# Layernormed LSH-weighted attention and gated feed-forward with residuals, per batch

A Trainium2 kernel in Tile, and a series of changes to it. Each change is traced through the code, then its result is given.

The kernel walks 1024 slots, one for each batch, head and 128-row query tile. In each slot TensorE writes a score tile into one of three `ps_s` buffers, and VectorE multiplies it by a bucket coefficient into a logit tile of `lpool` while taking the row maximum. Generators run by `Threads` place the rest between the slots: `prep`, `softmax`, `attend`, `residual`, `ffn` and `finish`, each advancing when its slot count, its credit and one of five PSUM bank names allow. Queries go through DRAM as three BF16 parts, which `gather` loads into `ql` and `qr` one head group ahead. Tracked tile dependencies supply the semaphores, and the code under `tc.manual_schedule()` sets the instruction order.

## The reference

~~~python
import numpy as np
import jax
import jax.numpy as jnp
def _softmax(x, axis=-1):
    return jax.nn.softmax(x, axis=axis)
def _gelu(x):
    return jax.nn.gelu(x, approximate=True)
def _silu(x):
    return jax.nn.silu(x)
def _sigmoid(x):
    return jax.nn.sigmoid(x)
def _layernorm(x, axis=-1, eps=1e-05):
    m = jnp.mean(x, axis=axis, keepdims=True)
    v = jnp.var(x, axis=axis, keepdims=True)
    return (x - m) / jnp.sqrt(v + eps)
def _scatter_add(tgt, idx, src, axis=0):
    return tgt.at[idx].add(src)
def _segment_sum(src, seg, n):
    return jax.ops.segment_sum(src, seg, n)
kernel_name = 'mk_sandwich_d1_jaxref_r8_681cf9'
def setup_inputs(seed: int=0):
    np.random.seed(seed)
    _w = jnp.asarray
    def _L0_attn_setup():
        import jax, jax.numpy as jnp
        import numpy as np
        H = 16
        NB = 64
        NH = 6
        key = jax.random.key(seed)
        k = jax.random.split(key, 6)
        E = 128
        B, S = (2, 256)
        return {'x': jax.random.normal(k[0], (B, S, E), jnp.float32), 'Wq': jax.random.normal(k[1], (E, E), jnp.float32) * E ** (-0.5), 'bq': jax.random.normal(k[2], (E,), jnp.float32) * 0.02, 'Wv': jax.random.normal(k[3], (E, E), jnp.float32) * E ** (-0.5), 'bv': jax.random.normal(k[4], (E,), jnp.float32) * 0.02, 'hyperplanes': jax.random.normal(k[5], (E // H + 1, NH), jnp.float32)}
    _L0_attn_in = _L0_attn_setup()
    def _L0_ffn_setup():
        import jax, jax.numpy as jnp
        import numpy as np
        D_IN, D_HID = (128, 512)
        def _ternary(key, shape):
            return jax.random.randint(key, shape, -1, 2).astype(jnp.float32)
        def _tlin(x, w, s):
            return jnp.einsum('bsi,oi->bso', x, w) * s
        key = jax.random.key(seed)
        ks = jax.random.split(key, 12)
        inv = lambda fan: 1.0 / np.sqrt(fan).astype(np.float32)
        return {'x': jax.random.normal(ks[0], (4, 256, D_IN), dtype=jnp.float32), 'w1_w': _ternary(ks[1], (D_HID, D_IN)), 'w1_s': jax.random.uniform(ks[2], (D_HID,), dtype=jnp.float32) * inv(D_IN), 'w2_w': _ternary(ks[3], (D_HID, D_IN)), 'w2_s': jax.random.uniform(ks[4], (D_HID,), dtype=jnp.float32) * inv(D_IN), 'h1_w': _ternary(ks[5], (D_HID, D_HID)), 'h1_s': jax.random.uniform(ks[6], (D_HID,), dtype=jnp.float32) * inv(D_HID), 'h2_w': _ternary(ks[7], (D_HID, D_HID)), 'h2_s': jax.random.uniform(ks[8], (D_HID,), dtype=jnp.float32) * inv(D_HID), 'w3_w': _ternary(ks[9], (D_IN, D_HID)), 'w3_s': jax.random.uniform(ks[10], (D_IN,), dtype=jnp.float32) * inv(D_HID)}
    _L0_ffn_in = _L0_ffn_setup()
    _d = {'L0_attn_x': _L0_attn_in['x'], 'L0_attn_Wq': _L0_attn_in['Wq'], 'L0_attn_bq': _L0_attn_in['bq'], 'L0_attn_Wv': _L0_attn_in['Wv'], 'L0_attn_bv': _L0_attn_in['bv'], 'L0_attn_hyperplanes': _L0_attn_in['hyperplanes'], 'L0_ffn_w1_w': _L0_ffn_in['w1_w'], 'L0_ffn_w1_s': _L0_ffn_in['w1_s'], 'L0_ffn_w2_w': _L0_ffn_in['w2_w'], 'L0_ffn_w2_s': _L0_ffn_in['w2_s'], 'L0_ffn_h1_w': _L0_ffn_in['h1_w'], 'L0_ffn_h1_s': _L0_ffn_in['h1_s'], 'L0_ffn_h2_w': _L0_ffn_in['h2_w'], 'L0_ffn_h2_s': _L0_ffn_in['h2_s'], 'L0_ffn_w3_w': _L0_ffn_in['w3_w'], 'L0_ffn_w3_s': _L0_ffn_in['w3_s']}
    _x0 = _d['L0_attn_x']
    _d['L0_attn_x'] = jax.random.normal(jax.random.fold_in(jax.random.key(seed), 1), (16, 512, 128), dtype=_x0.dtype)
    del _x0
    return _d
def reference(L0_attn_x, L0_attn_Wq, L0_attn_bq, L0_attn_Wv, L0_attn_bv, L0_attn_hyperplanes, L0_ffn_w1_w, L0_ffn_w1_s, L0_ffn_w2_w, L0_ffn_w2_s, L0_ffn_h1_w, L0_ffn_h1_s, L0_ffn_h2_w, L0_ffn_h2_s, L0_ffn_w3_w, L0_ffn_w3_s):
    def _L0_attn_ref(x, Wq, bq, Wv, bv, hyperplanes):
        import jax, jax.numpy as jnp
        import numpy as np
        H = 16
        NB = 64
        NH = 6
        B, S, E = x.shape
        Dh = E // H
        q = (x @ Wq.T + bq).reshape(B, S, H, Dh)
        v = (x @ Wv.T + bv).reshape(B, S, H, Dh)
        qa = jnp.concatenate([q, jnp.ones((B, S, H, 1), q.dtype)], axis=-1)
        proj = jnp.einsum('bshe,en->bshn', qa, hyperplanes)
        bits = (proj >= 0).astype(jnp.int32)
        buckets = jnp.einsum('bshn,n->bsh', bits, 2 ** jnp.arange(NH, dtype=jnp.int32))
        b_hs = buckets.transpose(0, 2, 1)
        q = q.transpose(0, 2, 1, 3)
        v = v.transpose(0, 2, 1, 3)
        scores = jnp.einsum('bhsd,bhtd->bhst', q, q) / jnp.sqrt(jnp.float32(E))
        same = (b_hs[:, :, :, None] == b_hs[:, :, None, :]).astype(scores.dtype)
        coeff = NB - 2 + same
        attn = jax.nn.softmax(scores * coeff, axis=-1)
        out = jnp.einsum('bhst,bhtd->bhsd', attn, v)
        return out.transpose(0, 2, 1, 3).reshape(B, S, E)
    def _L0_ffn_ref(x, w1_w, w1_s, w2_w, w2_s, h1_w, h1_s, h2_w, h2_s, w3_w, w3_s):
        import jax, jax.numpy as jnp
        import numpy as np
        D_IN, D_HID = (128, 512)
        def _ternary(key, shape):
            return jax.random.randint(key, shape, -1, 2).astype(jnp.float32)
        def _tlin(x, w, s):
            return jnp.einsum('bsi,oi->bso', x, w) * s
        h = jax.nn.silu(_tlin(x, w1_w, w1_s)) * _tlin(x, w2_w, w2_s)
        h = jax.nn.gelu(_tlin(h, h1_w, h1_s), approximate=False)
        h = jax.nn.gelu(_tlin(h, h2_w, h2_s), approximate=False)
        return _tlin(h, w3_w, w3_s)
    x = L0_attn_x
    x = x + _layernorm(_L0_attn_ref(_layernorm(x, axis=-1), L0_attn_Wq, L0_attn_bq, L0_attn_Wv, L0_attn_bv, L0_attn_hyperplanes), axis=-1)
    x = x + _layernorm(_L0_ffn_ref(_layernorm(x, axis=-1), L0_ffn_w1_w, L0_ffn_w1_s, L0_ffn_w2_w, L0_ffn_w2_s, L0_ffn_h1_w, L0_ffn_h1_s, L0_ffn_h2_w, L0_ffn_h2_s, L0_ffn_w3_w, L0_ffn_w3_s), axis=-1)
    return x
_drawn_inputs = setup_inputs
def setup_inputs(seed=0):
    import zlib
    import numpy as np
    out = dict(_drawn_inputs(seed))
    spreads = {}
    factors = {'L0_attn_bv': 3.199}
    for name, (base, spread) in spreads.items():
        noise = np.random.default_rng([zlib.crc32(name.encode()), seed]).standard_normal(out[name].shape)
        drawn = base * np.exp(spread * noise) if base else spread * noise
        out[name] = jnp.asarray(drawn.astype(out[name].dtype))
    for name, factor in factors.items():
        out[name] = (out[name] * factor).astype(out[name].dtype)
    return out
~~~

## The kernel

This version passes the check below.

~~~python
import math
from contextlib import ExitStack
import concourse.bass as bass
import concourse.tile as tile
from concourse import mybir
from concourse.bass import ts
from concourse.masks import make_identity
from concourse._compat import with_exitstack
F32 = mybir.dt.float32
BF16 = mybir.dt.bfloat16
AF = mybir.ActivationFunctionType
ALU = mybir.AluOpType
AX = mybir.AxisListType
PSUM = bass.MemoryType.PSUM
DRAM = bass.MemoryType.DRAM
P = 128
EPS = 1e-5
NBKT = 64
class Threads:
    def __init__(self, banks):
        self.banks = list(banks)
        self.all = []
        self.slot = 0
        self.credit = 0.0
    def spawn(self, gen, prio):
        self.all.append([prio, len(self.all), gen, None, None])
        self.all.sort(key=lambda t: (t[0], t[1]))
    def free(self, name):
        assert name not in self.banks
        self.banks.append(name)
    def _step(self, t, value=None):
        try:
            t[3] = t[2].send(value)
        except StopIteration:
            self.all.remove(t)
            return False
        if isinstance(t[3], (int, float)):
            t[3] = ("at", self.slot + t[3])
        return True
    def run(self, credit, cap=1.2):
        self.credit = min(self.credit + credit, cap if credit < 100 else credit)
        for t in list(self.all):
            alive = True
            while alive:
                want = t[3]
                if want is None:
                    alive = self._step(t)
                elif callable(want):
                    if not want():
                        break
                    alive = self._step(t)
                elif want[0] == "at":
                    if self.slot < want[1]:
                        break
                    alive = self._step(t)
                else:
                    if self.credit <= 0 or (want[0] == "bank" and not self.banks):
                        break
                    self.credit -= want[1]
                    alive = self._step(
                        t, self.banks.pop(0) if want[0] == "bank" else None
                    )
        self.slot += 1
@with_exitstack
def tile_lsh_attention_ffn(
    ctx: ExitStack,
    tc: tile.TileContext,
    x: bass.AP,
    wq_t: bass.AP,
    bq: bass.AP,
    wv_t: bass.AP,
    bv: bass.AP,
    hyper: bass.AP,
    w1_t: bass.AP,
    w1_s: bass.AP,
    w2_t: bass.AP,
    w2_s: bass.AP,
    h1_t: bass.AP,
    h1_s: bass.AP,
    h2_t: bass.AP,
    h2_s: bass.AP,
    w3_t: bass.AP,
    w3_s: bass.AP,
    out: bass.AP,
):
    nc = tc.nc
    B, S, E = x.shape
    NH = hyper.shape[1]
    DH = hyper.shape[0] - 1
    H = E // DH
    HID = w1_t.shape[1]
    NT = S // P
    NC = HID // P
    GH = 4
    NG = H // GH
    Q = P // GH
    DA = DH + 1
    NP = 3
    KS = NP * NP * DH
    BR, BC, BP = 3, 172, 174
    SCALE = 1.0 / math.sqrt(E)
    PAIR = 2
    SLOTS = H * NT
    N = B * SLOTS
    const = ctx.enter_context(tc.tile_pool(name="const", bufs=1))
    p1 = ctx.enter_context(tc.tile_pool(name="p1", bufs=1))
    p2 = ctx.enter_context(tc.tile_pool(name="p2", bufs=2))
    lpool = ctx.enter_context(tc.tile_pool(name="lpool", bufs=10))
    ps_s = ctx.enter_context(tc.tile_pool(name="ps_s", bufs=3, space=PSUM))
    ps_b = ctx.enter_context(tc.tile_pool(name="ps_b", bufs=1, space=PSUM))
    dram = ctx.enter_context(tc.tile_pool(name="dram", bufs=2, space=DRAM))
    th = Threads(["b0", "b1", "b2", "b3", "b4"])
    def bank(tag, name):
        return ps_b.tile([P, 512], F32, tag=tag, name=name)
    def load_x(b, what):
        xt = p2.tile([P, NT, E], F32, tag=f"xt{what}", name=f"xt{what}_{b}", bufs=1)
        nc.sync.dma_start(out=xt, in_=x[b].rearrange("(p t) e -> p t e", t=NT))
        return xt
    xt0 = load_x(0, "a")
    wq_sb = const.tile([E, E], F32, name="wq_sb")
    nc.scalar.dma_start(out=wq_sb, in_=wq_t)
    wv_sb = const.tile([E, E], F32, name="wv_sb")
    nc.scalar.dma_start(out=wv_sb, in_=wv_t)
    bv_sb = const.tile([P, E], F32, name="bv_sb")
    nc.scalar.dma_start(out=bv_sb, in_=bv.partition_broadcast(P))
    bq_sb = const.tile([E, 1], F32, name="bq_sb")
    nc.sync.dma_start(out=bq_sb, in_=bq.unsqueeze(1), allow_slow_non_contiguous=True)
    hyp = const.tile([E, NH], F32, name="hyp")
    nc.sync.dma_start(out=hyp, in_=hyper[0:DH].unsqueeze(0).to_broadcast([H, DH, NH]))
    hb_sb = const.tile([H * NH, 1], F32, name="hb_sb")
    nc.sync.dma_start(
        out=hb_sb,
        in_=hyper[DH].unsqueeze(0).unsqueeze(2).to_broadcast([H, NH, 1]),
        allow_slow_non_contiguous=True,
    )
    ident = const.tile([P, P], F32, name="ident")
    make_identity(nc, ident)
    mhalf = const.tile([P, NT], F32, name="mhalf")
    nc.gpsimd.memset(mhalf, -0.5)
    eps = const.tile([P, 1], F32, name="eps")
    nc.gpsimd.memset(eps, EPS)
    warm = const.tile([P, 1], F32, name="warm")
    nc.scalar.activation(warm, eps, AF.Exp)
    block = const.tile([E, H], F32, name="block")
    nc.vector.reduce_sum(
        block, ident.rearrange("r (h d) -> r h d", d=DH), axis=AX.X
    )
    hp_sb = const.tile([E, H, NH], F32, name="hp_sb")
    nc.vector.tensor_tensor(
        hp_sb,
        hyp.unsqueeze(1).to_broadcast([E, H, NH]),
        block.unsqueeze(2).to_broadcast([E, H, NH]),
        op=ALU.mult,
    )
    pwf = const.tile([H * NH, H], F32, name="pwf")
    nc.vector.memset(pwf, 0.0)
    idh = ident[0 : H * NH, 0 : H * NH].rearrange("r (h n) -> r h n", n=NH)
    for n in range(NH):
        nc.vector.scalar_tensor_tensor(
            pwf, idh[:, :, n], float(2**n), pwf, op0=ALU.mult, op1=ALU.add
        )
    pw = const.tile([H * NH, H], BF16, name="pw")
    nc.vector.tensor_copy(pw, pwf)
    VC = (H - 1) * DA + Q
    vaugs = []
    for i in range(2):
        va = const.tile([P, NT, VC], F32, name=f"vaug{i}")
        nc.vector.memset(va, 0.0)
        nc.vector.memset(
            va[:, :, 0 : H * DA].rearrange("p t (h d) -> p t h d", d=DA)[:, :, :, DH], 1.0
        )
        vaugs.append(va)
    bkts = []
    for i in range(2):
        bk = const.tile([H, BR, BP], BF16, name=f"bkt{i}")
        nc.vector.memset(bk, 0.0)
        bkts.append(bk)
    w_sb = {}
    def load_ffn():
        def load_w(src, nk, n, name):
            t = const.tile([P, nk, n], F32, name=name)
            nc.scalar.dma_start(out=t, in_=src.rearrange("(c p) o -> p c o", p=P))
            w_sb[name] = t
        def load_s(src, name):
            t = const.tile([P, NC], F32, name=name)
            nc.scalar.dma_start(
                out=t, in_=src.rearrange("(c p) -> p c", p=P), allow_slow_non_contiguous=True
            )
            w_sb[name] = t
        load_w(w1_t, 1, HID, "w1")
        load_w(w2_t, 1, HID, "w2")
        load_s(w1_s, "w1s")
        load_s(w2_s, "w2s")
        load_w(h1_t, NC, HID, "h1")
        load_s(h1_s, "h1s")
        load_w(h2_t, NC, HID, "h2")
        load_s(h2_s, "h2s")
        load_w(w3_t, NC, E, "w3")
        t = const.tile([P, E], F32, name="w3s")
        nc.scalar.dma_start(out=t, in_=w3_s.partition_broadcast(P))
        w_sb["w3s"] = t
    def norm(src, dst, hold, name):
        q = "r" if name[0] in "of" else name[0]
        st = p2.tile([P, NT, nc.vector.BN_STATS_DIM], F32, tag=f"st{q}", name=f"st_{name}")
        mv = hold[:, 0 : NT * nc.vector.BN_AGGR_DIM].rearrange("p (t m) -> p t m", t=NT)
        for t in range(NT):
            nc.vector.bn_stats(st[:, t, :], src[:, t, :])
            if t % 2:
                yield 1
        for t in range(NT):
            nc.vector.bn_aggr(mv[:, t, :], st[:, t, :])
        yield 1
        ve = p2.tile([P, NT], F32, tag=f"ve{q}", name=f"ve_{name}")
        rs = p2.tile([P, NT], F32, tag=f"rs{q}", name=f"rs_{name}")
        nm = p2.tile([P, NT], F32, tag=f"nm{q}", name=f"nm_{name}")
        nc.scalar.activation(ve, mv[:, :, 1], AF.Identity, bias=eps)
        nc.gpsimd.tensor_tensor(rs, ve, mhalf, op=ALU.pow)
        yield 5
        for t in range(NT):
            nc.vector.tensor_scalar(
                nm[:, t : t + 1],
                mv[:, t, 0:1],
                rs[:, t : t + 1],
                -1.0,
                op0=ALU.mult,
                op1=ALU.mult,
            )
        yield 1
        for t in range(NT):
            nc.scalar.activation(
                dst(t),
                src[:, t, :],
                AF.Identity,
                bias=nm[:, t : t + 1],
                scale=rs[:, t : t + 1],
            )
            if t == 1:
                yield 1
        yield 1
    def norm_transposed(src, name):
        xn = p1.tile([P, NT, E], F32, tag=f"xn{name[0]}", name=f"xn_{name}")
        k = yield ("bank", 0.0)
        tp = bank(k, f"tp_{name}")
        yield from norm(src, lambda t: xn[:, t, :], tp, name)
        yield ("pe", 0.7)
        for t in range(NT):
            nc.tensor.transpose(tp[:, ts(t, P)], xn[:, t, :], ident)
        yield 1
        xnt = p2.tile([P, S], F32, tag=f"xnt{name[0]}", name=f"xnt_{name}", bufs=1)
        nc.scalar.copy(xnt, tp)
        th.free(k)
        yield 1
        return xnt
    qds, bkds, bjs = {}, {}, {}
    done = {"av": -1, "x1": -1, "ffn": -1, "prep": -1}
    def prep(b, xt):
        xnt = yield from norm_transposed(xt, f"a{b}")
        k = yield ("bank", 0.87)
        qp = bank(k, f"qp_{b}")
        nc.tensor.matmul(qp, lhsT=wq_sb, rhs=xnt, start=True, stop=True)
        yield 1
        qs = p1.tile([E, S], F32, tag="qs", name=f"qs_{b}")
        nc.scalar.activation(qs, qp, AF.Identity, bias=bq_sb)
        qparts = [
            p1.tile([E, S], BF16, tag=f"q{i}", name=f"q{i}_{b}") for i in range(NP)
        ]
        nc.scalar.activation(qparts[0], qp, AF.Identity, bias=bq_sb)
        qd = dram.tile([NP, DH, H, S], BF16, tag="qd", name=f"qd_{b}")
        nc.sync.dma_start(out=qd[0].rearrange("d h s -> h d s"), in_=qparts[0])
        yield 1
        nc.vector.scalar_tensor_tensor(
            qp, qp, bq_sb, qparts[0], op0=ALU.add, op1=ALU.subtract
        )
        kp = yield ("bank", 0.87)
        pp = bank(kp, f"pp_{b}")
        nc.tensor.matmul(
            pp[0 : H * NH, :],
            lhsT=hp_sb.rearrange("e h n -> e (h n)"),
            rhs=qs,
            start=True,
            stop=True,
        )
        nc.scalar.copy(qparts[1], qp)
        yield 1
        bits = p1.tile([H * NH, S], BF16, tag="bits", name=f"bits_{b}")
        nc.vector.tensor_scalar(
            bits, pp[0 : H * NH, :], hb_sb, 0.0, op0=ALU.add, op1=ALU.is_ge
        )
        th.free(kp)
        yield 1
        nc.vector.tensor_tensor(qparts[2], qp, qparts[1], op=ALU.subtract)
        th.free(k)
        for i in range(1, NP):
            nc.sync.dma_start(out=qd[i].rearrange("d h s -> h d s"), in_=qparts[i])
        qds[b] = qd
        k = yield ("bank", 0.4)
        kp = yield ("bank", 0.4)
        bjp = bank(k, f"bjp_{b}")
        for t in range(NT):
            nc.tensor.matmul(
                bjp[:, ts(t, H)], lhsT=bits[:, ts(t, P)], rhs=pw, start=True, stop=True
            )
        bkp = bank(kp, f"bkp_{b}")
        nc.tensor.matmul(bkp[0:H, :], lhsT=pw, rhs=bits, start=True, stop=True)
        yield 1
        bj = p2.tile([P, NT * H], F32, tag="bj", name=f"bj_{b}")
        nc.vector.tensor_copy(bj, bjp[:, 0 : NT * H])
        bjs[b] = bj
        th.free(k)
        bk = bkts[b % 2]
        nc.scalar.copy(
            bk[:, 0 : BR - 1, 0:BC],
            bkp[0:H, 0 : (BR - 1) * BC].rearrange("h (r c) -> h r c", c=BC),
        )
        nc.scalar.copy(bk[:, BR - 1, 0 : S - (BR - 1) * BC], bkp[0:H, (BR - 1) * BC : S])
        th.free(kp)
        bkd = dram.tile([H, BR * BP], BF16, tag="bkd", name=f"bkd_{b}")
        nc.sync.dma_start(out=bkd, in_=bk.rearrange("h r c -> h (r c)"))
        bkds[b] = bkd
        done["prep"] = b
        yield lambda: done["av"] >= b - 2
        k = yield ("bank", 0.87)
        vp = bank(k, f"vp_{b}")
        for t in range(NT):
            nc.tensor.matmul(
                vp[:, ts(t, E)], lhsT=xnt[:, ts(t, P)], rhs=wv_sb, start=True, stop=True
            )
        yield 1
        nc.vector.tensor_tensor(
            vaugs[b % 2][:, :, 0 : H * DA].rearrange("p t (h d) -> p t h d", d=DA)[
                :, :, :, 0:DH
            ],
            vp.rearrange("p (t h d) -> p t h d", t=NT, d=DH),
            bv_sb.rearrange("p (h d) -> p h d", d=DH)
            .unsqueeze(1)
            .to_broadcast([P, NT, H, DH]),
            op=ALU.add,
        )
        th.free(k)
    groups = {}
    def gather(b, g):
        n = f"{b}_{g}"
        ql = p2.tile([KS, GH, S], BF16, tag="ql", name=f"ql_{n}")
        qr = p2.tile([KS, GH, S], BF16, tag="qr", name=f"qr_{n}")
        bb = p2.tile([P, GH, BR * BP], BF16, tag="bb", name=f"bb_{n}")
        src = qds[b][:, :, g * GH : (g + 1) * GH, :].rearrange("i d k s -> i d (k s)")
        nc.sync.dma_start(
            out=qr.rearrange("r k s -> r (k s)"),
            in_=src.rearrange("j d s -> (j d) s")
            .unsqueeze(0)
            .to_broadcast([NP, NP * DH, GH * S]),
        )
        for i in range(NP):
            nc.sync.dma_start(
                out=ql[i * NP * DH : (i + 1) * NP * DH].rearrange("r k s -> r (k s)"),
                in_=src[i].unsqueeze(0).to_broadcast([NP, DH, GH * S]),
            )
        nc.sync.dma_start(
            out=bb,
            in_=bkds[b][g * GH : (g + 1) * GH, :].partition_broadcast(P),
        )
        groups[b, g] = (ql, qr, bb)
    sps, cos, ls, mxs = {}, {}, {}, {}
    def where(i):
        j, t = divmod(i, NT)
        b, h = divmod(j, H)
        return b, h, t
    def scores(i):
        b, h, t = where(i)
        ql, qr, _ = groups[b, h // GH]
        k = h % GH
        sp = ps_s.tile([P, S], F32, tag="sp", name=f"sp_{i}")
        nc.tensor.matmul(
            sp, lhsT=ql[:, k, ts(t, P)], rhs=qr[:, k, :], start=True, stop=True
        )
        sps[i] = sp
    def coeff(i):
        b, h, t = where(i)
        bb = groups[b, h // GH][2]
        c = t * H + h
        co = p2.tile([P, BR * BC], BF16, tag="co", name=f"co_{i}", bufs=4)
        nc.vector.tensor_scalar(
            co,
            bb[:, h % GH, :].rearrange("p (r c) -> p r c", c=BP)[:, :, 0:BC],
            bjs[b][:, c : c + 1],
            float(NBKT - 2),
            op0=ALU.is_equal,
            op1=ALU.add,
        )
        cos[i] = co
    def logits(i):
        j, t = divmod(i, NT)
        if t == 0:
            assert len(ls) < 10
            ls[j] = lpool.tile([P, NT, S], F32, tag="l", name=f"l_{j}")
        if i % (PAIR * NT) == 0:
            mxs[j // PAIR] = p2.tile(
                [P, PAIR * NT], F32, tag="mx", name=f"mx_{j // PAIR}", bufs=3
            )
        r = i % (PAIR * NT)
        nc.vector.tensor_tensor_reduce(
            out=ls[j][:, t, :],
            in0=cos.pop(i)[:, 0:S],
            in1=sps.pop(i),
            scale=1.0,
            scalar=-3.0e38,
            op0=ALU.mult,
            op1=ALU.max,
            accum_out=mxs[j // PAIR][:, r : r + 1],
        )
    exps = [0]
    def softmax(m):
        NR = PAIR * NT
        yield 1
        k = yield ("bank", 0.1)
        mp = bank(k, f"mp_{m}")
        nc.tensor.transpose(mp[0:NR, 0:P], mxs.pop(m), ident)
        mr = p2.tile([NR, P], F32, tag="mr", name=f"mr_{m}")
        nc.scalar.copy(mr, mp[0:NR, 0:P])
        th.free(k)
        md = dram.tile([NR, P], F32, tag="md", name=f"md_{m}")
        nc.sync.dma_start(out=md, in_=mr)
        mb = p2.tile([P, PAIR, S], F32, tag="mb", name=f"mb_{m}", bufs=3)
        nc.sync.dma_start(
            out=mb.rearrange("p k s -> p (k s)"),
            in_=md.rearrange("r p -> (r p)").partition_broadcast(P),
        )
        yield 5
        for k in range(PAIR):
            j = m * PAIR + k
            nc.gpsimd.tensor_tensor(
                ls[j],
                ls[j],
                mb[:, k : k + 1, :].to_broadcast([P, NT, S]),
                op=ALU.subtract,
            )
            if k:
                nc.scalar.activation(ls[j - 1], ls[j - 1], AF.Exp, scale=SCALE)
            yield 5
        nc.scalar.activation(ls[j], ls[j], AF.Exp, scale=SCALE)
        yield 2
        if m % 2:
            yield from attend(m // 2)
    o_tiles = {}
    def attend(gg):
        b, g = divmod(gg, NG)
        n = f"{b}_{g}"
        va = vaugs[b % 2]
        kb = yield ("bank", 0.9)
        av = bank(kb, f"av_{n}")
        for t in range(NT):
            if t:
                yield ("pe", 0.9)
            for k in range(GH):
                c = (g * GH + k) * DA
                nc.tensor.matmul(
                    av[k * Q : (k + 1) * Q, :],
                    lhsT=va[:, t, c : c + Q],
                    rhs=ls[gg * GH + k][:, t, :],
                    start=(t == 0),
                    stop=(t == NT - 1),
                )
        for k in range(GH):
            ls.pop(gg * GH + k)
        if g == NG - 1:
            done["av"] = b
        yield 1
        avs = p1.tile([P, S], F32, tag="avs", name=f"avs_{n}")
        nc.scalar.copy(avs, av)
        th.free(kb)
        yield 1
        kb = yield ("bank", 0.7)
        op = bank(kb, f"op_{n}")
        for t in range(NT):
            nc.tensor.transpose(op[:, ts(t, P)], avs[:, ts(t, P)], ident)
        yield 1
        if g == 0:
            o_tiles[b] = p2.tile([P, NT, E], F32, tag="o", name=f"o_{b}")
        ov = op.rearrange("p (t k q) -> p t k q", t=NT, k=GH)
        rd = p2.tile([P, NT, GH], F32, tag="rd", name=f"rd_{n}")
        nc.vector.reciprocal(rd, ov[:, :, :, DH])
        nc.vector.tensor_tensor(
            o_tiles[b].rearrange("p t (g k d) -> p t g k d", g=NG, k=GH)[:, :, g],
            ov[:, :, :, 0:DH],
            rd.unsqueeze(3).to_broadcast([P, NT, GH, DH]),
            op=ALU.mult,
        )
        th.free(kb)
        if g == NG - 1:
            th.spawn(residual(b), 0)
    def residual(b):
        o = o_tiles.pop(b)
        xt = load_x(b, "r")
        kb = yield ("bank", 0.0)
        yb = bank(kb, f"yb_{b}")
        ybt = yb.rearrange("p (t e) -> p t e", t=NT)
        yield from norm(o, lambda t: ybt[:, t, :], yb, f"o{b}")
        x1 = p2.tile([P, NT, E], F32, tag="x1", name=f"x1_{b}")
        nc.vector.tensor_tensor(x1, ybt, xt, op=ALU.add)
        th.free(kb)
        yield 1
        xnt = yield from norm_transposed(x1, f"f{b}")
        th.spawn(ffn(b, x1, xnt), 2)
    def ffn(b, x1, xnt):
        yield lambda: done["ffn"] >= b - 1
        h = p2.tile([P, NC, S], F32, tag="h", name=f"h_{b}_0")
        def gate(c, which):
            kb = yield ("bank", 0.87)
            gp = bank(kb, f"{which}_{b}_{c}")
            nc.tensor.matmul(
                gp, lhsT=w_sb[which][:, 0, ts(c, P)], rhs=xnt, start=True, stop=True
            )
            return kb, gp
        for c0 in range(0, NC, 2):
            g1 = []
            for c in (c0, c0 + 1):
                g1.append((yield from gate(c, "w1")))
            g2 = yield from gate(c0, "w2")
            acts = []
            for c, (kb, gp) in zip((c0, c0 + 1), g1):
                a = p2.tile([P, S], F32, tag="a", name=f"a_{b}_{c}")
                nc.scalar.activation(a, gp, AF.Silu, scale=w_sb["w1s"][:, c : c + 1])
                th.free(kb)
                acts.append(a)
            for c, a in zip((c0, c0 + 1), acts):
                if c > c0:
                    g2 = yield from gate(c, "w2")
                yield 1
                kb, gp = g2
                nc.vector.scalar_tensor_tensor(
                    h[:, c, :], gp, w_sb["w2s"][:, c : c + 1], a, op0=ALU.mult, op1=ALU.mult
                )
                th.free(kb)
        for layer in (1, 2):
            w, s = w_sb[f"h{layer}"], w_sb[f"h{layer}s"]
            hin = h
            h = p2.tile([P, NC, S], F32, tag="h", name=f"h_{b}_{layer}")
            for c0 in range(0, NC, 2):
                got = []
                for c in (c0, c0 + 1):
                    kb = yield ("bank", 0.87)
                    hp = bank(kb, f"hp_{b}_{layer}_{c}")
                    for i in range(NC):
                        if i:
                            yield ("pe", 0.87)
                        nc.tensor.matmul(
                            hp,
                            lhsT=w[:, i, ts(c, P)],
                            rhs=hin[:, i, :],
                            start=(i == 0),
                            stop=(i == NC - 1),
                        )
                    got.append((kb, hp))
                for c, (kb, hp) in zip((c0, c0 + 1), got):
                    nc.scalar.activation(h[:, c, :], hp, AF.Gelu, scale=s[:, c : c + 1])
                    th.free(kb)
        kb = yield ("bank", 0.9)
        yp = bank(kb, f"yp_{b}")
        for t in range(NT):
            if t:
                yield ("pe", 0.9)
            for i in range(NC):
                nc.tensor.matmul(
                    yp[:, ts(t, E)],
                    lhsT=h[:, i, ts(t, P)],
                    rhs=w_sb["w3"][:, i, :],
                    start=(i == 0),
                    stop=(i == NC - 1),
                )
        done["ffn"] = b
        yield 1
        th.spawn(finish(b, x1, kb, yp), 0)
    def finish(b, x1, kb, yp):
        y = p1.tile([P, NT, E], F32, tag="y", name=f"y_{b}")
        nc.vector.tensor_tensor(
            y,
            yp.rearrange("p (t e) -> p t e", t=NT),
            w_sb["w3s"].unsqueeze(1).to_broadcast([P, NT, E]),
            op=ALU.mult,
        )
        th.free(kb)
        yield 1
        kb = yield ("bank", 0.0)
        yb = bank(kb, f"yn_{b}")
        ybt = yb.rearrange("p (t e) -> p t e", t=NT)
        yield from norm(y, lambda t: ybt[:, t, :], yb, f"y{b}")
        z = p1.tile([P, NT, E], F32, tag="z", name=f"z_{b}")
        nc.vector.tensor_tensor(z, ybt, x1, op=ALU.add)
        th.free(kb)
        nc.sync.dma_start(out=out[b].rearrange("(p t) e -> p t e", t=NT), in_=z)
    AHEAD = 2
    CREDIT = 1.1
    with tc.manual_schedule():
        th.spawn(prep(0, xt0), 1)
        while done["prep"] < 0:
            th.run(100.0)
        gather(0, 0)
        xt1 = load_x(1, "a")
        load_ffn()
        th.run(100.0)
        for i in range(AHEAD):
            scores(i)
        coeff(0)
        for i in range(N):
            b, r = divmod(i, SLOTS)
            if r == 0 and b + 1 < B:
                th.spawn(prep(b + 1, xt1), 1)
            if r == SLOTS // 2 and b + 2 < B:
                xt1 = load_x(b + 2, "a")
            if i % (GH * NT) == 0 and i + GH * NT < N:
                nb, nr = divmod(i + GH * NT, SLOTS)
                assert done["prep"] >= nb
                gather(nb, nr // (GH * NT))
            if i and i % (PAIR * NT) == 0:
                th.spawn(softmax(i // (PAIR * NT) - 1), 0)
            if i + AHEAD < N:
                scores(i + AHEAD)
            if i + 1 < N:
                coeff(i + 1)
            logits(i)
            th.run(CREDIT)
        th.spawn(softmax(N // (PAIR * NT) - 1), 0)
        while th.all:
            th.run(CREDIT)
_INS = [
    ("L0_attn_x", False),
    ("L0_attn_Wq", True),
    ("L0_attn_bq", False),
    ("L0_attn_Wv", True),
    ("L0_attn_bv", False),
    ("L0_attn_hyperplanes", False),
    ("L0_ffn_w1_w", True),
    ("L0_ffn_w1_s", False),
    ("L0_ffn_w2_w", True),
    ("L0_ffn_w2_s", False),
    ("L0_ffn_h1_w", True),
    ("L0_ffn_h1_s", False),
    ("L0_ffn_h2_w", True),
    ("L0_ffn_h2_s", False),
    ("L0_ffn_w3_w", True),
    ("L0_ffn_w3_s", False),
]
_OUT = ((16, 512, 128), "float32")
def kernel(**inputs):
    import numpy as _np
    import concourse.bacc as _bacc
    import concourse.tile as _tile
    from concourse import mybir as _mybir
    from concourse.bass_utils import run_bass_kernel_spmd as _run
    nc = _bacc.Bacc("TRN2", target_bir_lowering=False, num_devices=1)
    arrays, args = {}, []
    for name, turned in _INS:
        a = _np.asarray(inputs[name])
        a = _np.ascontiguousarray(a.T if turned else a)
        arrays[f"in_{name}_dram"] = a
        args.append(
            nc.dram_tensor(
                f"in_{name}_dram", a.shape, _mybir.dt.from_np(a.dtype), kind="ExternalInput"
            ).ap()
        )
    shape, dtype = _OUT
    args.append(
        nc.dram_tensor(
            "out_0_dram", shape, _mybir.dt.from_np(_np.dtype(dtype)), kind="ExternalOutput"
        ).ap()
    )
    with _tile.TileContext(nc) as tc:
        tile_lsh_attention_ffn(tc, *args)
    r = _run(nc, [arrays], core_ids=[0])
    return r.results[0]["out_0_dram"]
~~~

## The check

Each version is built for the chip and then run in the instruction-level simulator with its race detector on. The run must end, and the outputs must be finite and agree with the reference within bounds. A version can fail by a data race (a PSUM bank conflict among them), a semaphore race, a deadlock, NaN or inf, wrong values, a read of memory that it has not written, or a refusal by the build. The simulator fills memory that was never written with NaN and refuses most reads of bytes that still belong to an earlier tile. Tile gives a tile its slot at its first write; tiles of one tag take their slots in the order in which the code first writes them, while other ready work may be reordered; a deadlock over slots is found when the kernel is built.

## Change 1, to the kernel above

~~~diff
--- before.py
+++ after.py
@@ -113,7 +113,7 @@
     def bank(tag, name):
         return ps_b.tile([P, 512], F32, tag=tag, name=name)
     def load_x(b, what):
-        xt = p2.tile([P, NT, E], F32, tag=f"xt{what}", name=f"xt{what}_{b}", bufs=1)
+        xt = p2.tile([P, NT, E], F32, tag=f"xt{what}", name=f"xt{what}_{b}", bufs=2 if what == "a" else 1)
         nc.sync.dma_start(out=xt, in_=x[b].rearrange("(p t) e -> p t e", t=NT))
         return xt
     xt0 = load_x(0, "a")
@@ -265,8 +265,8 @@
             p1.tile([E, S], BF16, tag=f"q{i}", name=f"q{i}_{b}") for i in range(NP)
         ]
         nc.scalar.activation(qparts[0], qp, AF.Identity, bias=bq_sb)
-        qd = dram.tile([NP, DH, H, S], BF16, tag="qd", name=f"qd_{b}")
-        nc.sync.dma_start(out=qd[0].rearrange("d h s -> h d s"), in_=qparts[0])
+        qd = dram.tile([H, NP, DH, S], BF16, tag="qd", name=f"qd_{b}")
+        nc.sync.dma_start(out=qd[:, 0], in_=qparts[0])
         yield 1
         nc.vector.scalar_tensor_tensor(
             qp, qp, bq_sb, qparts[0], op0=ALU.add, op1=ALU.subtract
@@ -291,7 +291,7 @@
         nc.vector.tensor_tensor(qparts[2], qp, qparts[1], op=ALU.subtract)
         th.free(k)
         for i in range(1, NP):
-            nc.sync.dma_start(out=qd[i].rearrange("d h s -> h d s"), in_=qparts[i])
+            nc.sync.dma_start(out=qd[:, i], in_=qparts[i])
         qds[b] = qd
         k = yield ("bank", 0.4)
         kp = yield ("bank", 0.4)
@@ -343,17 +343,18 @@
         ql = p2.tile([KS, GH, S], BF16, tag="ql", name=f"ql_{n}")
         qr = p2.tile([KS, GH, S], BF16, tag="qr", name=f"qr_{n}")
         bb = p2.tile([P, GH, BR * BP], BF16, tag="bb", name=f"bb_{n}")
-        src = qds[b][:, :, g * GH : (g + 1) * GH, :].rearrange("i d k s -> i d (k s)")
-        nc.sync.dma_start(
-            out=qr.rearrange("r k s -> r (k s)"),
-            in_=src.rearrange("j d s -> (j d) s")
-            .unsqueeze(0)
-            .to_broadcast([NP, NP * DH, GH * S]),
-        )
+        src = qds[b][g * GH : (g + 1) * GH]
         for i in range(NP):
+            rows = slice(i * NP * DH, (i + 1) * NP * DH)
             nc.sync.dma_start(
-                out=ql[i * NP * DH : (i + 1) * NP * DH].rearrange("r k s -> r (k s)"),
-                in_=src[i].unsqueeze(0).to_broadcast([NP, DH, GH * S]),
+                out=ql[rows],
+                in_=src[:, i]
+                .rearrange("k d s -> d k s")
+                .unsqueeze(0)
+                .to_broadcast([NP, DH, GH, S]),
+            )
+            nc.sync.dma_start(
+                out=qr[rows], in_=src.rearrange("k j d s -> (j d) k s")
             )
         nc.sync.dma_start(
             out=bb,
@@ -589,7 +590,7 @@
         th.free(kb)
         nc.sync.dma_start(out=out[b].rearrange("(p t) e -> p t e", t=NT), in_=z)
     AHEAD = 2
-    CREDIT = 1.1
+    CREDIT = 1.0
     with tc.manual_schedule():
         th.spawn(prep(0, xt0), 1)
         while done["prep"] < 0:
~~~

The change gives the "a" input tile two buffers, stores qd head-first, rewrites the gather DMAs to match, and sets CREDIT to 1.0. Two things are to be checked: whether the DMAs from qd fill ql and qr with matching shapes and the same row order as before, and whether the threads at CREDIT 1.0 keep within the limits on ls, done["prep"] and the tile slots.

`qparts[i]` has rows h·8 + d, and `qd[:, i]` is [16, 8, 512], so both walk h, d, s alike. `ql[rows]` is [24, 4, 512] and takes three copies of [8, 4, 512], so row i·24 + j·8 + d holds part i. `src.rearrange("k j d s -> (j d) k s")` is also [24, 4, 512], and that row of `qr` holds part j. Shapes and order match the kernel's.

A run earns 1.0 and a grant costs at most 0.9, so every run has credit for at least one grant. `attend(0)` starts in iteration 34 and pops four `ls` entries by run 37, before `logits(40)` counts them. The slots themselves must fit in SBUF.

Rounded to 32 bytes and leaving out the `st` tiles, `const` takes 33,440 bytes per partition and `p1` 16,384. `p2` takes 82,528, of which `bufs=2 if what == "a" else 1` adds 2,048. The Trainium skill's SBUF page leaves about 208 KiB, so at most about 80,500 remain. `lpool` needs 10·4·512·4 = 81,920, so it cannot be placed.

Verdict: the build refuses it.

Result: the version was refused by the build.

~~~text
ValueError: Not enough space for pool "lpool" with 80 kb per partition, max_allocated=0 in MemoryType.SB. There was 78.03125 kb per partition left
  Pool allocated at kernel.py:108
  line 669, in kernel: tile_lsh_attention_ffn(tc, *args)
~~~

## Change 2, to the kernel above

~~~diff
--- before.py
+++ after.py
@@ -183,7 +183,7 @@
             w_sb[name] = t
         def load_s(src, name):
             t = const.tile([P, NC], F32, name=name)
-            nc.scalar.dma_start(
+            nc.sync.dma_start(
                 out=t, in_=src.rearrange("(c p) -> p c", p=P), allow_slow_non_contiguous=True
             )
             w_sb[name] = t
@@ -197,7 +197,7 @@
         load_s(h2_s, "h2s")
         load_w(w3_t, NC, E, "w3")
         t = const.tile([P, E], F32, name="w3s")
-        nc.scalar.dma_start(out=t, in_=w3_s.partition_broadcast(P))
+        nc.sync.dma_start(out=t, in_=w3_s.partition_broadcast(P))
         w_sb["w3s"] = t
     def norm(src, dst, hold, name):
         q = "r" if name[0] in "of" else name[0]
~~~

The change issues the load_s scale DMAs and the w3s broadcast DMA from nc.sync instead of nc.scalar, leaving the weight matrices on nc.scalar. Two things are to be checked: whether every read of w1s, w2s, h1s, h2s and w3s in ffn and finish waits for its own load, and whether no DMA ahead of these on nc.sync waits on work that needs them.

`w1s`, `w2s`, `h1s`, `h2s` and `w3s` are five separate `const` tiles, each written once, by its DMA. `ffn` reads the first four as per-partition scalars on ScalarE and VectorE, and `finish` reads `w3s` on VectorE. The wait is derived from the tile that is read, so each reader waits for that DMA's full count whichever engine issued it. The Trainium skill's DMA page states that the full 16 means all data landed. Every read is covered.

Ahead on `nc.sync` stand `load_x(0, "a")`, three constant loads, the stores of `prep(0)`, `gather(0, 0)` and `load_x(1, "a")`. The last reuses the single `xta` slot and waits for the reads of `xt0`, all in `prep(0)`. For their data the stores and gathers also wait only on `prep(0)` and the `bkts` memsets, and nothing there reads `w_sb`.

The first reader of `w_sb` is `ffn(0)`, spawned after `residual(0)`. The five DMAs write fresh tiles, so their data makes them wait on no earlier work themselves. A scale load has 512 four-byte runs over 16 engines, 32 each, and no tile changes size.

Verdict: it passes the check.

Result: the version passed the check.

## Change 3, on top of change 2

~~~diff
--- before.py
+++ after.py
@@ -125,33 +125,24 @@
     nc.scalar.dma_start(out=bv_sb, in_=bv.partition_broadcast(P))
     bq_sb = const.tile([E, 1], F32, name="bq_sb")
     nc.sync.dma_start(out=bq_sb, in_=bq.unsqueeze(1), allow_slow_non_contiguous=True)
-    hyp = const.tile([E, NH], F32, name="hyp")
-    nc.sync.dma_start(out=hyp, in_=hyper[0:DH].unsqueeze(0).to_broadcast([H, DH, NH]))
+    hp_sb = const.tile([E, H, NH], F32, name="hp_sb")
+    nc.vector.memset(hp_sb, 0.0)
     hb_sb = const.tile([H * NH, 1], F32, name="hb_sb")
-    nc.sync.dma_start(
-        out=hb_sb,
-        in_=hyper[DH].unsqueeze(0).unsqueeze(2).to_broadcast([H, NH, 1]),
-        allow_slow_non_contiguous=True,
-    )
+    for h in range(H):
+        nc.sync.dma_start(
+            out=hp_sb[h * DH : (h + 1) * DH, h, :], in_=hyper[0:DH, :]
+        )
+        nc.sync.dma_start(
+            out=hb_sb[h * NH : (h + 1) * NH, :],
+            in_=hyper[DH].unsqueeze(1),
+            allow_slow_non_contiguous=True,
+        )
     ident = const.tile([P, P], F32, name="ident")
     make_identity(nc, ident)
     mhalf = const.tile([P, NT], F32, name="mhalf")
     nc.gpsimd.memset(mhalf, -0.5)
     eps = const.tile([P, 1], F32, name="eps")
     nc.gpsimd.memset(eps, EPS)
-    warm = const.tile([P, 1], F32, name="warm")
-    nc.scalar.activation(warm, eps, AF.Exp)
-    block = const.tile([E, H], F32, name="block")
-    nc.vector.reduce_sum(
-        block, ident.rearrange("r (h d) -> r h d", d=DH), axis=AX.X
-    )
-    hp_sb = const.tile([E, H, NH], F32, name="hp_sb")
-    nc.vector.tensor_tensor(
-        hp_sb,
-        hyp.unsqueeze(1).to_broadcast([E, H, NH]),
-        block.unsqueeze(2).to_broadcast([E, H, NH]),
-        op=ALU.mult,
-    )
     pwf = const.tile([H * NH, H], F32, name="pwf")
     nc.vector.memset(pwf, 0.0)
     idh = ident[0 : H * NH, 0 : H * NH].rearrange("r (h n) -> r h n", n=NH)
@@ -179,7 +170,7 @@
     def load_ffn():
         def load_w(src, nk, n, name):
             t = const.tile([P, nk, n], F32, name=name)
-            nc.scalar.dma_start(out=t, in_=src.rearrange("(c p) o -> p c o", p=P))
+            nc.sync.dma_start(out=t, in_=src.rearrange("(c p) o -> p c o", p=P))
             w_sb[name] = t
         def load_s(src, name):
             t = const.tile([P, NC], F32, name=name)
@@ -265,8 +256,6 @@
             p1.tile([E, S], BF16, tag=f"q{i}", name=f"q{i}_{b}") for i in range(NP)
         ]
         nc.scalar.activation(qparts[0], qp, AF.Identity, bias=bq_sb)
-        qd = dram.tile([NP, DH, H, S], BF16, tag="qd", name=f"qd_{b}")
-        nc.sync.dma_start(out=qd[0].rearrange("d h s -> h d s"), in_=qparts[0])
         yield 1
         nc.vector.scalar_tensor_tensor(
             qp, qp, bq_sb, qparts[0], op0=ALU.add, op1=ALU.subtract
@@ -290,8 +279,9 @@
         yield 1
         nc.vector.tensor_tensor(qparts[2], qp, qparts[1], op=ALU.subtract)
         th.free(k)
-        for i in range(1, NP):
-            nc.sync.dma_start(out=qd[i].rearrange("d h s -> h d s"), in_=qparts[i])
+        qd = dram.tile([NP, E, S], BF16, tag="qd", name=f"qd_{b}")
+        for i in range(NP):
+            nc.sync.dma_start(out=qd[i], in_=qparts[i])
         qds[b] = qd
         k = yield ("bank", 0.4)
         kp = yield ("bank", 0.4)
@@ -343,18 +333,14 @@
         ql = p2.tile([KS, GH, S], BF16, tag="ql", name=f"ql_{n}")
         qr = p2.tile([KS, GH, S], BF16, tag="qr", name=f"qr_{n}")
         bb = p2.tile([P, GH, BR * BP], BF16, tag="bb", name=f"bb_{n}")
-        src = qds[b][:, :, g * GH : (g + 1) * GH, :].rearrange("i d k s -> i d (k s)")
-        nc.sync.dma_start(
-            out=qr.rearrange("r k s -> r (k s)"),
-            in_=src.rearrange("j d s -> (j d) s")
-            .unsqueeze(0)
-            .to_broadcast([NP, NP * DH, GH * S]),
+        src = qds[b][:, g * GH * DH : (g + 1) * GH * DH, :].rearrange(
+            "i (k d) s -> i d k s", d=DH
         )
         for i in range(NP):
-            nc.sync.dma_start(
-                out=ql[i * NP * DH : (i + 1) * NP * DH].rearrange("r k s -> r (k s)"),
-                in_=src[i].unsqueeze(0).to_broadcast([NP, DH, GH * S]),
-            )
+            for j in range(NP):
+                r0 = (i * NP + j) * DH
+                nc.sync.dma_start(out=ql[r0 : r0 + DH], in_=src[i])
+                nc.sync.dma_start(out=qr[r0 : r0 + DH], in_=src[j])
         nc.sync.dma_start(
             out=bb,
             in_=bkds[b][g * GH : (g + 1) * GH, :].partition_broadcast(P),
@@ -391,7 +377,7 @@
     def logits(i):
         j, t = divmod(i, NT)
         if t == 0:
-            assert len(ls) < 10
+            assert len(ls) < 10, (i, sorted(ls), th.banks, [(t[0], t[3]) for t in th.all])
             ls[j] = lpool.tile([P, NT, S], F32, tag="l", name=f"l_{j}")
         if i % (PAIR * NT) == 0:
             mxs[j // PAIR] = p2.tile(
@@ -434,13 +420,14 @@
                 mb[:, k : k + 1, :].to_broadcast([P, NT, S]),
                 op=ALU.subtract,
             )
-            if k:
-                nc.scalar.activation(ls[j - 1], ls[j - 1], AF.Exp, scale=SCALE)
-            yield 5
-        nc.scalar.activation(ls[j], ls[j], AF.Exp, scale=SCALE)
-        yield 2
-        if m % 2:
-            yield from attend(m // 2)
+            yield 4
+        yield 1
+        for k in range(PAIR):
+            j = m * PAIR + k
+            nc.scalar.activation(ls[j], ls[j], AF.Exp, scale=SCALE)
+            yield 3
+        if m % (GH // PAIR) == GH // PAIR - 1:
+            th.spawn(attend(m // (GH // PAIR)), 0)
     o_tiles = {}
     def attend(gg):
         b, g = divmod(gg, NG)
@@ -589,13 +576,12 @@
         th.free(kb)
         nc.sync.dma_start(out=out[b].rearrange("(p t) e -> p t e", t=NT), in_=z)
     AHEAD = 2
-    CREDIT = 1.1
+    CREDIT = 1.0
     with tc.manual_schedule():
         th.spawn(prep(0, xt0), 1)
         while done["prep"] < 0:
             th.run(100.0)
         gather(0, 0)
-        xt1 = load_x(1, "a")
         load_ffn()
         th.run(100.0)
         for i in range(AHEAD):
@@ -604,9 +590,7 @@
         for i in range(N):
             b, r = divmod(i, SLOTS)
             if r == 0 and b + 1 < B:
-                th.spawn(prep(b + 1, xt1), 1)
-            if r == SLOTS // 2 and b + 2 < B:
-                xt1 = load_x(b + 2, "a")
+                th.spawn(prep(b + 1, load_x(b + 1, "a")), 1)
             if i % (GH * NT) == 0 and i + GH * NT < N:
                 nb, nr = divmod(i + GH * NT, SLOTS)
                 assert done["prep"] >= nb
@@ -621,7 +605,7 @@
             th.run(CREDIT)
         th.spawn(softmax(N // (PAIR * NT) - 1), 0)
         while th.all:
-            th.run(CREDIT)
+            th.run(4.0, 4.0)
 _INS = [
     ("L0_attn_x", False),
     ("L0_attn_Wq", True),
~~~

The change fills hp_sb and hb_sb by per-head DMAs, re-lays qd and its gathers, respaces softmax, spawns attend as its own thread, loads x later, and alters the credits. Two things are to be checked: whether the hp_sb DMAs land after its memset and fill exactly the diagonal blocks, and whether attend pops its ls entries before logits meets assert len(ls) < 10.

`nc.vector.memset(hp_sb, 0.0)` writes the whole tile, and each DMA into `hp_sb[h * DH : (h + 1) * DH, h, :]` overlaps it, so the tracked write order makes the DMA wait. Sixteen heads of 8 rows cover 128 rows, six columns each: exactly the diagonal blocks. `hb_sb` gets 16·6 = 96 rows, all of them. The first place holds.

`softmax(1)` is spawned in iteration 16. Its yields put the bank request in run 17, the subtractions in 22 and 26, the exponentials in 31 and 34, and `th.spawn(attend(m // (GH // PAIR)), 0)` in 37. `run` walks `list(self.all)`, a copy, so `attend(0)` first steps in run 38.

It needs four grants of 0.9 before `ls.pop`. Run 38 holds at most 1.2 and run 39 adds 1.0, which is 2.2; three grants leave at most -0.5, so the fourth is refused. In iteration 40 `logits(i)` comes before `th.run(CREDIT)`: t is 0, j is 10, and `ls` still holds all of 0 to 9. `assert len(ls) < 10` fails and the build stops.

Verdict: the build refuses it.

Result: the version was refused by the build.

~~~text
AssertionError: (40, [0, 1, 2, 3, 4, 5, 6, 7, 8, 9], ['b2', 'b4', 'b0', 'b3'], [(0, ('at', 62)), (0, ('at', 62)), (0, ('pe', 0.9)), (0, None)])
  line 652, in kernel: tile_lsh_attention_ffn(tc, *args)
  line 604, in tile_lsh_attention_ffn: logits(i)
  line 380, in logits: assert len(ls) < 10, (i, sorted(ls), th.banks, [(t[0], t[3]) for t in th.all])
~~~

## Change 4, to the kernel above

~~~diff
--- before.py
+++ after.py
@@ -105,7 +105,7 @@
     const = ctx.enter_context(tc.tile_pool(name="const", bufs=1))
     p1 = ctx.enter_context(tc.tile_pool(name="p1", bufs=1))
     p2 = ctx.enter_context(tc.tile_pool(name="p2", bufs=2))
-    lpool = ctx.enter_context(tc.tile_pool(name="lpool", bufs=10))
+    lpool = ctx.enter_context(tc.tile_pool(name="lpool", bufs=8))
     ps_s = ctx.enter_context(tc.tile_pool(name="ps_s", bufs=3, space=PSUM))
     ps_b = ctx.enter_context(tc.tile_pool(name="ps_b", bufs=1, space=PSUM))
     dram = ctx.enter_context(tc.tile_pool(name="dram", bufs=2, space=DRAM))
~~~

The change lowers the buffer count of lpool, which holds the logit tiles l_j, from ten to eight and leaves the rest of the kernel as it was. Two things are to be checked: whether the attend matmuls that last read l_j are issued before logits first writes l_{j+8}, and whether the bound in assert len(ls) < 10 guarantees a free lpool slot at that write.

`softmax(1)` is spawned in iteration 16. Its yields of 1, 5, 5, 5 and 2 bring it to `attend(0)` in run 34, not before. That generator reads `ls[0][:, t, :]` for t = 0 to 3, so the slot of `ls[0]` is freed only after the t = 3 matmuls. `logits(32)` makes the first write of `ls[8]`, two iterations before the first of those reads is issued.

At i = 32 `ls` has eight entries, 0 to 7. `assert len(ls) < 10` accepts that, since it counts dictionary entries up to ten, while `lpool` now has eight slots and all are held. The assertion guarantees no slot.

VectorE therefore stands at `logits(32)`, waiting for `attend(0)` on TensorE. `ps_s` has three buffers, held by the scores of 32, 33 and 34. `scores(35)`, issued in iteration 33, needs the buffer of 32, whose only reader is `logits(32)`. Under `tc.manual_schedule()` the code sets TensorE's order, so the `attend(0)` matmuls stand behind `scores(35)`. Each waits for the other, and the circle is closed.

Verdict: it deadlocks.

Result: the version deadlocked.

~~~text
DeadlockException: Deadlock detected!
Tile l_8_532 (needed by I-534, InstCustomDveAnt from kernel.py::401) is waiting for a slot of tag 'l' of pool 'lpool' (bufs=8); all of that tag's slots are held by l_0_242, l_1_280, l_2_301, l_3_343, l_4_389, l_5_445, l_6_467, l_7_500.
Tile sp_35_536 (needed by I-537, InstMatmult from kernel.py::373) is waiting for a slot of tag 'sp' of pool 'ps_s' (bufs=3); all of that tag's slots are held by sp_32_507, sp_33_513, sp_34_528.
If the tiles on a line above must be live at the same time, raise bufs= for their tag or give some of them another tag.
  line 667, in kernel: with _tile.TileContext(nc) as tc:
~~~
